# A change to a kernel

A Trainium2 kernel in Tile. Each change is traced through the code before it is run; then its result is given, and at the end why.

## The reference

~~~python
import numpy as np
import jax
import jax.numpy as jnp
def _softmax(x, axis=-1):
    return jax.nn.softmax(x, axis=axis)
def _gelu(x):
    return jax.nn.gelu(x, approximate=True)
def _silu(x):
    return jax.nn.silu(x)
def _sigmoid(x):
    return jax.nn.sigmoid(x)
def _layernorm(x, axis=-1, eps=1e-05):
    m = jnp.mean(x, axis=axis, keepdims=True)
    v = jnp.var(x, axis=axis, keepdims=True)
    return (x - m) / jnp.sqrt(v + eps)
def _scatter_add(tgt, idx, src, axis=0):
    return tgt.at[idx].add(src)
def _segment_sum(src, seg, n):
    return jax.ops.segment_sum(src, seg, n)
kernel_name = 'mk_gnn_resnorm_d1_gnn_r8_f15b8b'
def setup_inputs(seed: int=0):
    np.random.seed(seed)
    _w = jnp.asarray
    def _rec_inputs():
        import jax
        import jax.numpy as jnp
        _gk = jax.random.key(seed)
        x = -0.0002117 + 1 * jax.random.normal(jax.random.fold_in(_gk, 1), (6250, 256), jnp.float32)
        src = jax.random.randint(jax.random.fold_in(_gk, 2), (100000,), 0, 6250, jnp.int32)
        dst = jnp.minimum((6250 * jax.random.uniform(jax.random.fold_in(_gk, 3), (100000,)) ** 2.0).astype(jnp.int32), 49999)
        _o = jnp.argsort(dst, stable=True)
        src = src[_o]
        dst = dst[_o]
        return (x, src, dst)
    x, src, dst = _rec_inputs()
    def _L0_gnn_setup():
        import jax, jax.numpy as jnp
        import numpy as np
        N_NODES = 12500
        N_EDGES = 200000
        NFEAT, NHID, NCLASS = (256, 512, 256)
        def _init_params(key):
            ks = jax.random.split(key, 8)
            s = 0.02
            p = {'W1a': jax.random.normal(ks[0], (NFEAT, NHID), jnp.float32) * s, 'b1a': jnp.zeros((NHID,), jnp.float32), 'W1b': jax.random.normal(ks[1], (NHID, NHID), jnp.float32) * s, 'b1b': jnp.zeros((NHID,), jnp.float32), 'W2a': jax.random.normal(ks[2], (NHID, NHID), jnp.float32) * s, 'b2a': jnp.zeros((NHID,), jnp.float32), 'W2b': jax.random.normal(ks[3], (NHID, NCLASS), jnp.float32) * s, 'b2b': jnp.zeros((NCLASS,), jnp.float32), 'eps1': jnp.zeros((), jnp.float32), 'eps2': jnp.zeros((), jnp.float32)}
            return p
        def _gin_agg(h, src, dst, eps, n_nodes):
            agg = jax.ops.segment_sum(h[src], dst, num_segments=n_nodes)
            return (1.0 + eps) * h + agg
        key = jax.random.key(seed)
        kx, ke, kp = jax.random.split(key, 3)
        x = jax.random.normal(kx, (N_NODES, NFEAT), jnp.float32)
        edge_index = jax.random.randint(ke, (2, N_EDGES), 0, N_NODES, jnp.int64)
        inp = {'x': x, 'edge_index': edge_index}
        inp.update(_init_params(kp))
        return inp
    _L0_gnn_all = _L0_gnn_setup()
    _L0_gnn_in = {k: v for k, v in _L0_gnn_all.items() if k in ('W1a', 'b1a', 'W1b', 'b1b', 'W2a', 'b2a', 'W2b', 'b2b', 'eps1', 'eps2')}
    del _L0_gnn_all
    return {'x': x, 'src': src, 'dst': dst, 'L0_gnn_W1a': _L0_gnn_in['W1a'], 'L0_gnn_b1a': _L0_gnn_in['b1a'], 'L0_gnn_W1b': _L0_gnn_in['W1b'], 'L0_gnn_b1b': _L0_gnn_in['b1b'], 'L0_gnn_W2a': _L0_gnn_in['W2a'], 'L0_gnn_b2a': _L0_gnn_in['b2a'], 'L0_gnn_W2b': _L0_gnn_in['W2b'], 'L0_gnn_b2b': _L0_gnn_in['b2b'], 'L0_gnn_eps1': _L0_gnn_in['eps1'], 'L0_gnn_eps2': _L0_gnn_in['eps2']}
def reference(x, src, dst, L0_gnn_W1a, L0_gnn_b1a, L0_gnn_W1b, L0_gnn_b1b, L0_gnn_W2a, L0_gnn_b2a, L0_gnn_W2b, L0_gnn_b2b, L0_gnn_eps1, L0_gnn_eps2):
    import jax
    import jax.numpy as jnp
    def _L0_gnn_ref(x, edge_index, W1a, b1a, W1b, b1b, W2a, b2a, W2b, b2b, eps1, eps2):
        import jax, jax.numpy as jnp
        import numpy as np
        N_NODES = 12500
        N_EDGES = 200000
        NFEAT, NHID, NCLASS = (256, 512, 256)
        def _init_params(key):
            ks = jax.random.split(key, 8)
            s = 0.02
            p = {'W1a': jax.random.normal(ks[0], (NFEAT, NHID), jnp.float32) * s, 'b1a': jnp.zeros((NHID,), jnp.float32), 'W1b': jax.random.normal(ks[1], (NHID, NHID), jnp.float32) * s, 'b1b': jnp.zeros((NHID,), jnp.float32), 'W2a': jax.random.normal(ks[2], (NHID, NHID), jnp.float32) * s, 'b2a': jnp.zeros((NHID,), jnp.float32), 'W2b': jax.random.normal(ks[3], (NHID, NCLASS), jnp.float32) * s, 'b2b': jnp.zeros((NCLASS,), jnp.float32), 'eps1': jnp.zeros((), jnp.float32), 'eps2': jnp.zeros((), jnp.float32)}
            return p
        def _gin_agg(h, src, dst, eps, n_nodes):
            agg = jax.ops.segment_sum(h[src], dst, num_segments=n_nodes)
            return (1.0 + eps) * h + agg
        src, dst = (edge_index[0], edge_index[1])
        n = x.shape[0]
        h = _gin_agg(x, src, dst, eps1, n)
        h = jax.nn.relu(h @ W1a + b1a)
        h = jax.nn.relu(h @ W1b + b1b)
        h = _gin_agg(h, src, dst, eps2, n)
        h = jax.nn.relu(h @ W2a + b2a)
        out = h @ W2b + b2b
        return out
    edge_index = jnp.stack([src, dst])
    x = _layernorm(x + _L0_gnn_ref(x, edge_index, L0_gnn_W1a, L0_gnn_b1a, L0_gnn_W1b, L0_gnn_b1b, L0_gnn_W2a, L0_gnn_b2a, L0_gnn_W2b, L0_gnn_b2b, L0_gnn_eps1, L0_gnn_eps2), axis=-1)
    return x
~~~

## The kernel

This version passes the check below. Parts that the changes do not touch are left out, as marked.

~~~python
import math
from contextlib import ExitStack
import concourse.bass as bass
import concourse.tile as tile
from concourse import mybir
from concourse.masks import make_identity
from concourse._compat import with_exitstack
F32 = mybir.dt.float32
I32 = mybir.dt.int32
F16 = mybir.dt.float16
BF16 = mybir.dt.bfloat16
AF = mybir.ActivationFunctionType
ALU = mybir.AluOpType
AX = mybir.AxisListType
P = 128
EPS_LN = 1e-5
GRP = 20
PARTS = 4
SLOTS = 32
BURST = 4
PIECES = 6
HEAVY = (6, 5)
# ... lines 23 to 29 stand in the diff
ACCS = 8
LAG = 7
BLOCKS = 2
BANKS = 8
BANK = 512
SPREAD = 5.0
TILES = 2
# ... lines 37 to 45 left out
def span(N, E, e, n, sigmas, extra=0):
    per = E * E / (2.0 * N * e)
    root = (sigmas + math.sqrt(sigmas * sigmas + 4 * n)) / 2
    return root * root / per + 1 + extra
def counted(N, E, tiles):
    def node(e):
        return N * min((e + deviation(e, E)) / E, 1.0) ** 2
    total = 0
    while (
        node((total + PARTS) * P) < tiles * P
        and span(N, E, (total + PARTS) * P, P, SIGMAS) <= W
    ):
        total += PARTS
    taken, at = [], 0
    for n in (8, 4, 2, 1):
        a = at
        while at + n <= total and span(N, E, (at + n) * P, n * P, SIGMAS) <= W:
            at += n
        if at > a:
            taken.append((a, at, n))
    return total, taken
def steps(N, E, taken, tiles):
    def reached(c):
        return N * min((c * P + deviation(c * P, E)) / E, 1.0) ** 2
    todo = sorted(((c, n) for a, b, n in taken for c in range(a, b, n)), reverse=True)
    return todo, [
        max(i for i, (c, n) in enumerate(todo) if reached(c + n) >= t * P) for t in range(tiles)
    ]
def lowest_from(N, E, nodes, chunks):
    c = 0
    while c < chunks and N * max((c * P - deviation(c * P, E)) / E, 0.0) ** 2 < nodes:
        c += 1
    return c
def places(N, E, c, chunks):
    def node(e, side):
        return N * min(max((e + side * deviation(e, E)) / E, 0.0), 1.0) ** 2
# ... lines 82 to 94 left out
def spread(groups, N, E, work, dense):
# ... lines 96 to 100 left out
    low, high = 0.0, max(per) + work / sum(chunks)
    for _ in range(60):
        level = (low + high) / 2
        if sum(n * max(level - p, 0.0) for n, p in zip(chunks, per)) < work:
            low = level
# ... lines 106 to 126 left out
):
    nc = tc.nc
    N, D = x.shape
    E = src.shape[0]
    H = w1a.shape[1]
    KD, KH = D // P, H // P
    NT = -(-N // P)
    NCH = -(-E // P)
    NC, taken = counted(N, E, HEAVY[0])
    STEPS, END = steps(N, E, taken, HEAVY[0])
# ... lines 137 to 140 left out
    NG = len(groups)
# ... lines 142 to 153 left out
    const = ctx.enter_context(tc.tile_pool(name="const", bufs=1))
    dram = ctx.enter_context(tc.tile_pool(name="dram", bufs=1, space=bass.MemoryType.DRAM))
    h1 = dram.tile([N, H], F32, name="h1")
# ... lines 157 to 176 left out
    numbers = const.tile([P, NT * W], mybir.dt.float16, name="numbers")
    nc.gpsimd.iota(numbers, pattern=[[1, NT * W]], base=0, channel_multiplier=0,
                   allow_small_or_imprecise_dtypes=True)
    members = {}
    for g, (c0, h) in enumerate(groups):
# ... lines 182 to 189 left out
        for number in (1, 2)
# ... lines 191 to 210 left out
    def together(first, others):
        for o in others:
            tc.add_manual_dep(first.ins, o.ins.name, SYNC, reason="together")
# ... lines 214 to 218 left out
    with tc.tile_pool(name="prep", bufs=2) as prep, tc.tile_pool(
        name="prepp", bufs=2, space=bass.MemoryType.PSUM
    ) as prepp:
        first = prep.tile([P, P], F32, tag="first", name="first", bufs=1)
# ... lines 223 to 249 left out
        def load(a, to, c0):
            m = min(P, NCH - c0)
            raw = prep.tile([P, P], I32, tag="raw", name="raw", bufs=8)
            if c0 + m > full:
                nc.vector.memset(raw, 0)
                m1 = full - c0
                if m1:
                    nc.sync.dma_start(
                        raw[:m1], a[c0 * P : full * P].rearrange("(c e) -> c e", e=P)
                    )
                nc.sync.dma_start(
                    raw[m1 : m1 + 1, :rest], a[full * P :].rearrange("(c e) -> c e", c=1)
                )
            else:
                nc.sync.dma_start(
                    raw[:m], a[c0 * P : (c0 + m) * P].rearrange("(c e) -> c e", e=P)
                )
            rawf = prep.tile([P, P], F32, tag="rawf", name="rawf", bufs=4)
            nc.vector.tensor_copy(rawf[:m], raw[:m])
            tp = prepp.tile([P, P], F32, tag="tp", name="tp")
            nc.tensor.transpose(tp[:, :m], rawf[:m, :], ident[:m, :m])
            nc.vector.tensor_copy(to[:, c0 : c0 + m], tp[:, :m])
        at_first = sorted({c // P * P for i in range(PIECES) for c, _ in pieces[1][i][1]})
        for c0 in at_first:
# ... lines 274 to 276 left out
        for c0 in range(0, NCH, P):
            load(dst, dsti, c0)
        for c0 in range(0, NCH, P):
# ... lines 280 to 295 left out
        for g0, g1 in runs:
# ... lines 297 to 301 left out
            for j in range(PARTS):
                at = slice(j * SLOTS, (j + 1) * SLOTS)
# ... lines 304 to 326 left out
        wb = prep.tile([P, NG], I32, tag="wb", name="wb", bufs=1)
        nc.vector.tensor_scalar(wb, basei, P - 1, None, op0=ALU.bitwise_and)
        own = prep.tile([P, NG], F32, tag="own", name="own", bufs=1)
        nc.vector.scalar_tensor_tensor(own, wb, part, tb, op0=ALU.is_gt, op1=ALU.add)
# ... lines 331 to 356 left out
        room = prep.tile([P, 2, NG], F32, tag="room", name="room", bufs=1)
        nc.vector.tensor_tensor(room[:, 0, :], tb, lowest, op=ALU.subtract)
        nc.vector.tensor_tensor(room[:, 1, :], highest, most, op=ALU.subtract)
        nc.vector.tensor_reduce(worst[:, 2:4], room, axis=AX.X, op=ALU.min)
# ... lines 361 to 363 left out
        cp = prepp.tile([P, NC], F32, tag="cp", name="cp", bufs=1)
        nc.tensor.matmul(cp, first, dstf[:, :NC], start=True, stop=True)
        for a, b, n in taken:
            nc.vector.tensor_tensor(
                near[:, a:b].rearrange("p (s c) -> p s c", c=n),
                dstf[:, a:b].rearrange("p (s c) -> p s c", c=n),
                cp[:, a:b].rearrange("p (s c) -> p s c", c=n)[:, :, 0:1].to_broadcast(
# ... lines 371 to 375 left out
        nc.vector.tensor_scalar(start, start, RING * P - 1, None, op0=ALU.bitwise_and)
        nc.vector.tensor_reduce(worst[:, 4:5], near, axis=AX.X, op=ALU.max)
        nc.vector.tensor_reduce(worst[:, 5:6], near, axis=AX.X, op=ALU.min)
        nc.vector.tensor_scalar(bad[:, 4:5], worst[:, 4:5], float(W - 1), None, op0=ALU.is_gt)
        nc.vector.tensor_scalar(bad[:, 5:6], worst[:, 5:6], 0.0, None, op0=ALU.is_lt)
        ends = [STEPS[e][0] for e in END] + [NC]
        assert HEAVY[0] == HEAVY[1] or ends[HEAVY[1]] >= NC2
        for t in range(HEAVY[0]):
# ... lines 384 to 390 left out
        if NC > EXACT:
            apart = prep.tile([P, NC - EXACT], F32, tag="apart", name="apart", bufs=1)
            nc.vector.tensor_tensor(apart, dstf[:, EXACT:NC], dstf[:, : NC - EXACT], op=ALU.subtract)
            j = slice(7 + HEAVY[0], 8 + HEAVY[0])
            nc.vector.tensor_reduce(worst[:, j], apart, axis=AX.X, op=ALU.min)
            nc.vector.tensor_scalar(bad[:, j], worst[:, j], 1.0, None, op0=ALU.is_lt)
        if HEAVY[0] > RING:
            j = slice(8 + HEAVY[0], 9 + HEAVY[0])
            nc.vector.tensor_reduce(worst[:, j], dstf[:, LOW:NC], axis=AX.X, op=ALU.min)
            nc.vector.tensor_scalar(
                bad[:, j], worst[:, j], float((HEAVY[0] - RING) * P), None, op0=ALU.is_lt
            )
        fp = prepp.tile([1, 9 + HEAVY[0]], F32, tag="fp", name="fp", bufs=1)
        nc.tensor.matmul(fp, ones, bad, start=True, stop=True)
        fsum = prep.tile([1, 1], F32, tag="fsum", name="fsum", bufs=1)
        nc.vector.tensor_reduce(fsum, fp, axis=AX.X, op=ALU.add)
        nc.vector.tensor_copy(flag, fsum)
    e1 = const.tile([P, 2], F32, name="e1")
# ... lines 409 to 424 stand in the diff
        nc.scalar.dma_start(b1a_s, b1a.rearrange("(k p) -> p k", p=P))
        nc.scalar.dma_start(b2a_s, b2a.rearrange("(k p) -> p k", p=P))
    b1b_s = const.tile([P, H], F32, name="b1b_s")
    nc.scalar.dma_start(b1b_s, b1b.partition_broadcast(P))
    lneps = const.tile([P, 1], F32, name="lneps")
    nc.vector.memset(lneps, EPS_LN)
    def rows(t):
        return min(P, N - t * P)
    def thirds(to, of):
        nc.scalar.copy(to[0], of)
        nc.vector.tensor_tensor(of, of, to[0], op=ALU.subtract)
        nc.scalar.copy(to[1], of)
        nc.vector.tensor_tensor(to[2], of, to[1], op=ALU.subtract)
    def norm(pool, y, m, r):
# ... lines 439 to 446 left out
        o = pool.tile([P, D], F32, tag="o", name="o", bufs=3)
# ... lines 448 to 451 left out
    def ordered(ctx):
        odram = ctx.enter_context(
            tc.tile_pool(name="odram", bufs=1, space=bass.MemoryType.DRAM)
        )
        ctx.enter_context(tc.manual_schedule())
        ranges = [range(k, min(k + RANGE, NT)) for k in range(0, NT, RANGE)]
        kept = [
            odram.tile([len(ranges), P, RANGE, n * P], F16, name=f"kept{i}")
# ... lines 460 to 466 stand in the diff
                return range(lo[g] if number == 1 else max(lo[g], tiles), hi[g] + 1)
            first_use, last_use = {}, {}
            for k, g in enumerate(order):
                for t in reach(g):
                    first_use.setdefault(t, k)
                    last_use[t] = k
            heavy = list(range(tiles))
            ts = [t for t in range(tiles, NT) if last_use[t] < len(order) - 1]
            tail = [t for t in range(tiles, NT) if last_use[t] == len(order) - 1]
            blocks = [l[i : i + TILES] for l in (heavy, ts, tail) for i in range(0, len(l), TILES)]
            kk = width // P
            edge = ctx.enter_context(tc.tile_pool(name=f"edge{number}", bufs=3))
            dense = ctx.enter_context(tc.tile_pool(name=f"dense{number}", bufs=2))
            psum = ctx.enter_context(
                tc.tile_pool(name=f"psum{number}", bufs=1, space=bass.MemoryType.PSUM)
# ... lines 482 to 489 left out
            if number == 2:
                late = edge.tile([P, PIECES * BURST * D], F32, name="late", bufs=1)
                places.append(late)
            sels = {}
            once = number == 1
            left = {
                t: (0 if t >= tiles else 1 if once else len(ranges)) for t in range(NT)
            }
            turned = {}
            uses = {t: 0 for t in range(NT)}
            for g in order:
                for t in reach(g):
                    uses[t] += 1
            def whole(ts):
                return sum(rows(t) == P for t in ts)
            def seed(ts):
                while len(held) >= ACCS:
                    if not blockwise.todo:
                        due(all=True)
                    assert blockwise.todo
# ... lines 510 to 512 left out
                a = edge.tile([P, TILES, width], F32, tag="acc", name="acc", bufs=ACCS)
                n = whole(ts)
                if n:
                    nc.sync.dma_start(
                        a[:, :n, :],
                        table[ts[0] * P : (ts[0] + n) * P, :].rearrange("(k p) d -> p k d", p=P),
# ... lines 519 to 527 left out
            def select(g):
                if g in sels:
                    return
                c0, h = groups[g]
# ... lines 532 to 603 left out
            def block(ts):
# ... lines 605 to 617 left out
                zt = dense.tile([P, kk, TILES * P], F32, tag="zt", name="zt")
                for i, t in enumerate(ts):
                    m = rows(t)
                    pt = place(kk * P, whole=True)
                    a = acc.pop(t)
                    for k in range(kk):
# ... lines 624 to 626 left out
                    def turn(ap, t=t, i=i, m=m):
                        to = zt[:, :, i * P : i * P + m]
                        ap = ap.rearrange("p (k j) -> p k j", j=P)[:, :, :m]
                        if t in turned:
                            nc.vector.tensor_tensor(to, ap, turned[t][:, :, :m], op=ALU.add)
# ... lines 632 to 636 left out
                    yield 0.11 * kk
                while pending:
                    yield None
                ht = dense.tile([P, KH, TILES * P], F32, tag="ht", name="ht")
                for f in range(KH):
                    ph = place(TILES * P, whole=True)
                    for k in range(kk):
                        nc.tensor.matmul(
                            ph[0][:, :nb], wa[:, k, f * P : (f + 1) * P], zt[:, k, :nb],
                            start=(k == 0), stop=(k == kk - 1),
                        )
                    result(ph, lambda ap, f=f: nc.scalar.activation(
                        ht[:, f, :nb], ap[:, :nb], AF.Relu, bias=ba[:, f : f + 1]
                    ))
                    yield 0.00167 * kk * nb
                while pending:
                    yield None
                for i, t in enumerate(ts):
                    m = rows(t)
                    po = place(wide, whole=True)
                    for f in range(KH):
                        nc.tensor.matmul(
                            po[0][:m], ht[:, f, i * P : i * P + m], wb[:, f, :],
                            start=(f == 0), stop=(f == KH - 1),
                        )
                    result(po, lambda ap, t=t, m=m, i=i: finish(dense, t, m, ap, i, early))
                    yield 0.00167 * KH * wide
# ... lines 664 to 675 stand in the diff
                            xr[:, :n, :],
                            table[ks[0] * P : (ks[0] + n) * P, :].rearrange("(k p) d -> p k d", p=P),
                        )
                    if n < len(ks):
                        nc.sync.dma_start(xr[: rows(ks[n]), n, :], table[ks[n] * P : N, :])
                    units.append((ks, n, xr))
                return units
            def pieces_of(units):
# ... lines 684 to 690 stand in the diff
                        b = min(a + at_once, n)
                        thirds([xp[:, i, a:b, :] for i in range(3)], xr[:, a:b, :])
                    if n < len(ks):
                        m = rows(ks[n])
                        thirds([xp[:m, i, n, :] for i in range(3)], xr[:m, n, :])
                    for j, k in enumerate(ks):
# ... lines 697 to 730 stand in the diff
                        nc.vector.tensor_tensor(acc[t], ap, acc[t], op=ALU.add)
                        left[t] -= 1
# ... lines 733 to 744 stand in the diff
                        ci = dense.tile([P, RANGE, m], F16, tag="ci", name="ci", bufs=3)
                        nc.sync.dma_start(ci[:, : len(ks), :], kept[1][r, :, : len(ks), :])
# ... lines 747 to 753 stand in the diff
                ready(0)
                sums = [place(n) for _ in range(kk)]
                if high:
                    more = place(kk * m, whole=True)
                for r, ks in enumerate(ranges):
                    bring(r + 2)
                    if r + 1 < len(ranges):
                        loaded[r + 1] = load(r + 1)
                    nc.sync.dma_start(
                        kept[0][r, :, : len(ks), :], at[:, ks[0] : ks[0] + len(ks), :n]
                    )
                    for j, k in enumerate(ks):
                        if j == len(ks) // 2:
# ... lines 767 to 773 stand in the diff
                                )
                                if high:
                                    nc.tensor.matmul(
                                        more[0][:, f * m : (f + 1) * m], x_,
                                        aside_[r][: rows(k), j, :],
                                        start=(k == 0 and h == 0 and f == 0),
                                        stop=(k == NT - 1 and h == 2 and f == kk - 1),
                                        skip_group_check=True,
                                    )
                        yield COLUMN * 3 * kk * (n + m)
                result = edge.tile([P, kk, n + m], F32, name="turned", bufs=1)
                todo = kk + bool(high)
                def kept_all():
                    nonlocal todo
                    todo -= 1
                    if not todo:
                        for i, t in enumerate(heavy):
                            turned[t] = result[:, :, i * P : (i + 1) * P]
                            left[t] -= 1
                for f in range(kk):
                    def keep(ap, f=f):
                        nc.scalar.copy(result[:, f, :n], ap)
                        kept_all()
                    complete(sums[f])
                    take_later(sums[f], keep)
                if high:
                    def keep_more(ap):
                        nc.scalar.copy(result[:, :, n:], ap.rearrange("p (f c) -> p f c", c=m))
                        kept_all()
# ... lines 803 to 813 stand in the diff
                spot = edge.tile([P, NC], F32, tag="spot", name="spot", bufs=1)
                nc.vector.tensor_copy(spot, si)
                nc.vector.scalar_tensor_tensor(
                    spot, spot, float(W), near, op0=ALU.mult, op1=ALU.add
                )
# ... lines 819 to 833 stand in the diff
                        ready.append((a, b, made))
                def add(c, cs):
                    nonlocal added
                    v = nc.values_load(
                        start[0:1, c : c + 1], engines=[mybir.EngineType.DVE],
                        min_val=0, max_val=RING * P - 1,
                        skip_runtime_bounds_check_because="it is taken modulo RING * P",
                    )
                    to = at[:, :, bass.ds(v, W)]
                    nc.vector.tensor_tensor(
                        to, cs.rearrange("p (k w) -> p k w", w=W), to, op=ALU.add
                    )
                    added += 1
                def step():
                    c, n = todo.pop(0)
                    pc = place(NT * W)
                    for i in range(n):
                        a, b, made = ready.pop(0)
# ... lines 852 to 854 left out
                        if i < n - 1:
                            yield STEP
                    complete(pc)
                    take_later(pc, lambda ap: add(c, ap))
                    yield STEP + ADD
# ... lines 860 to 864 left out
                def set_aside():
                    m = (tiles - RING) * P
                    nc.vector.tensor_tensor(
                        at[:, :, :W], at[:, :, RING * P :], at[:, :, :W], op=ALU.add
                    )
                    for r, ks in enumerate(ranges):
                        here = at[:, ks[0] : ks[0] + len(ks), :m]
                        nc.sync.dma_start(kept[1][r, :, : len(ks), :], here)
                        later(3, lambda here=here: clear(here))
                        yield 0.3
                for _ in range(AHEAD):
                    make()
                yield 3.0
                for k in range(0, NT, 7):
                    nc.vector.memset(at[:, k : k + 7, :], 0)
                    yield 1.0
                done = 0
                def advance(upto):
                    nonlocal done
                    while done < upto:
                        done += 1
                        yield from step()
                apart = sum(c >= LOW for c, n in STEPS)
                if tiles > RING:
                    first = END[RING] + 1
                    assert first < apart
                    yield from advance(first)
                    away = set_aside()
                    for i in range(apart - first):
                        yield from advance(first + i + 1)
                        if added >= first and 2 * i >= apart - first:
                            yield next(away, 0.0)
                    while added < first:
                        yield 0.0
                    yield from away
                    while cleared < len(ranges):
                        yield 0.0
# ... lines 902 to 908 stand in the diff
                    self.credit = 0.0
                    self.todo = []
                    self.hands = hands
                    self.over = []
                def step(self):
                    for w in self.todo[: self.hands]:
                        if w not in self.over:
                            cost = next(w, self)
                            if cost is self:
                                self.over.append(w)
                            elif cost is not None:
                                self.credit -= cost
                                break
                    while self.todo and self.todo[0] in self.over:
                        self.over.remove(self.todo.pop(0))
                def pump(self):
                    self.credit = min(self.credit + self.rate, 4.0)
                    first = True
                    while self.credit > 0 and self.hands == 1 or self.credit > 0 and first:
                        first = False
# ... lines 929 to 932 left out
            unseeded = [b for b in blocks if b[0] >= tiles]
            waiting = list(blocks)
            if number == 2:
                for i in range(PIECES):
                    gathered[i] = gather(number, i, table, width, *places)
            for b in blocks:
                if b[0] < tiles:
                    seed(b)
            due(all=True)
            select(order[0])
            select(order[1])
            blockwise = Queue(4.0, BLOCKS)
            work = COLUMN * 3 * tiles * NT * width
            if number == 1:
                work += 8.0 + STEP * NC + ADD * len(STEPS)
                aside = counting()
            else:
                aside = products()
            rates = spread(
                groups[BEGIN[number - 1] :], N, E, PACES[number - 1] * work, 0.00167 * KH * (width + wide)
            )
# ... lines 954 to 960 stand in the diff
            for k, g in enumerate(order):
                while unseeded and (
                    first_use[unseeded[0][0]] <= k + (2 if groups[g][1] == 1 else 1)
# ... lines 964 to 969 stand in the diff
                sel, to = sels.pop(g)
                parts = [[c for c, b in members[g] if b == i] for i in range(PARTS)]
                while upto < len(pieces[number]) and pieces[number][upto][0] == g:
                    rows_, reads = gathered.pop(upto)
                    for j, (c, b) in enumerate(pieces[number][upto][1]):
                        mm = nc.tensor.matmul(
                            pm[0][b * SLOTS : (b + 1) * SLOTS],
                            sel[:, c - c0, :], rows_[:, j, :],
# ... lines 978 to 982 left out
                    gathered[upto + PIECES] = gather(number, upto + PIECES, table, width, *places)
                    for c, b in pieces[number][upto][1]:
# ... lines 985 to 988 left out
                def add_group(ap, g=g, to=to, parts=parts):
                    split = edge.tile([P, width], F32, tag="split", name="split", bufs=3)
                    used = SLOTS * sum(1 for p in parts if p)
                    nc.scalar.copy(split[:used], ap[:used])
                    def add(ap):
                        for t in reach(g):
                            nc.vector.scalar_tensor_tensor(
                                acc[t], ap, mask[:, t - lo[g], g : g + 1], acc[t],
                                op0=ALU.mult, op1=ALU.add,
                            )
                            uses[t] -= 1
                    def unite():
                        pu = place(width, whole=True)
                        nc.tensor.matmul(
                            pu[0], to[:used], split[:used], start=True, stop=True
                        )
                        take_later(pu, add)
                    later(2, unite)
                complete(pm)
                take_later(pm, add_group)
                if k + 2 < len(order):
# ... lines 1010 to 1019 stand in the diff
            h = dense.tile([P, H], F32, tag="h1r", name="h1r", bufs=3)
            nc.vector.tensor_tensor(h[:m], po[:m], b1b_s[:m], op=ALU.add)
            nc.scalar.activation(h[:m], h[:m], AF.Relu)
            nc.scalar.dma_start(h1[t * P : t * P + m, :], h[:m])
        def conclude1(dense, ts, early):
            return iter(())
        def prepare2(dense, ts):
            n = sum(rows(t) == P for t in ts)
            r = dense.tile([P, TILES, D], F32, tag="r", name="r")
            if n:
                nc.sync.dma_start(
                    r[:, :n, :],
                    x[ts[0] * P : (ts[0] + n) * P, :].rearrange("(k p) d -> p k d", p=P),
                )
            mv = dense.tile([P, TILES, 2], F32, tag="mv", name="mv")
            if n < len(ts):
                nc.sync.dma_start(r[: rows(ts[n]), n, :], x[ts[n] * P : N, :])
                nc.vector.memset(mv, 0.0)
            return r, mv
        def finish2(dense, t, m, po, i, early):
            r, mv = early
            y = r[:, i, :]
            nc.vector.tensor_tensor(y[:m], po[:m], y[:m], op=ALU.add)
            nc.vector.tensor_tensor(y[:m], y[:m], b2b_s[:m], op=ALU.add)
            st = dense.tile([P, 6], F32, tag="st", name="st", bufs=3)
            nc.vector.bn_stats(st[:m], y[:m])
            nc.vector.bn_aggr(mv[:m, i, :], st[:m])
        def conclude2(dense, ts, early):
            r, mv = early
            n = len(ts)
            sd = dense.tile([P, TILES], F32, tag="sd", name="sd")
            nc.scalar.activation(sd[:, :n], mv[:, :n, 1], AF.Sqrt, bias=lneps)
            yield 0.5
            rs = dense.tile([P, TILES], F32, tag="rs", name="rs")
            nc.vector.reciprocal(rs[:, :n], sd[:, :n])
            for i, t in enumerate(ts):
                m = rows(t)
# ... lines 1057 to 1059 left out
                )
                if m < P:
                    nc.sync.dma_start(out[t * P : N, :], r[:m, i, :])
            n = sum(rows(t) == P for t in ts)
            if n:
                nc.sync.dma_start(
                    out[ts[0] * P : (ts[0] + n) * P, :].rearrange("(k p) d -> p k d", p=P),
# ... lines 1067 to 1076 stand in the diff
            tc.tile_pool(name="gdram", bufs=1, space=bass.MemoryType.DRAM)
# ... lines 1078 to 1083 stand in the diff
        before = edge.tile([P, P], F32, name="before", bufs=1)
        nc.gpsimd.memset(before, 1.0)
        nc.gpsimd.affine_select(
            out=before, in_=before, pattern=[[-1, P]], compare_op=ALU.is_gt, fill=0.0,
            base=0, channel_multiplier=1,
        )
        spare = edge.tile([P, 1], F32, name="spare", bufs=1)
        nc.vector.tensor_scalar(spare, part, float(N + 1), None, op0=ALU.add)
        to = edge.tile([P, NCP], F32, name="to", bufs=1)
# ... lines 1093 to 1097 left out
        move = edge.tile([P, NCP], F32, name="move", bufs=1)
        nc.vector.tensor_scalar(move, to, -1.0, spare, op0=ALU.mult, op1=ALU.add)
        add_to = edge.tile([P, NCP], I32, name="add_to", bufs=1)
        zeros = edge.tile([P, 1600], F32, name="zeros", bufs=1)
        nc.vector.memset(zeros, 0.0)
        def zero(acc, width):
            flat = acc.rearrange("(p r) d -> p (r d)", p=P)
            total = ROWS // P * width
# ... lines 1106 to 1108 left out
        def zero_spare(acc, width):
            n = ROWS - N
            for r in range(0, n, P):
                m = min(P, n - r)
                nc.scalar.dma_start(acc[N + r : N + r + m, :], zeros[:m, :width])
        zero_spare(acc1[0], D)
        for a in acc1[1:]:
            zero(a, D)
        for t in range(NT):
            m = rows(t)
            r = dense.tile([P, D], F32, tag="r", name="r", bufs=3)
            nc.sync.dma_start(r[:m], x[t * P : t * P + m, :])
            s = dense.tile([P, D], F32, tag="seed1", name="seed1", bufs=3)
            nc.vector.tensor_scalar(s[:m], r[:m], e1[:m, 0:1], None, op0=ALU.mult)
            nc.sync.dma_start(acc1[0][t * P : t * P + m, :], s[:m])
        for a in acc2[1:]:
            zero(a, H)
        zero_spare(acc2[0], H)
        def aggregate(ctx, table, width, accs, find_rows):
            edge = ctx.enter_context(tc.tile_pool(name=f"gsums{width}", bufs=2))
            psum = ctx.enter_context(
                tc.tile_pool(name=f"gsump{width}", bufs=1, space=bass.MemoryType.PSUM)
# ... lines 1131 to 1134 left out
            def gather(c0):
                if c0 >= NCH:
                    return
                g = edge.tile([P, GGRP, width], F32, tag="g", name="g")
# ... lines 1139 to 1197 left out
        def mlp(ctx, accs, width, wa, ba, wb, wide, finish):
            psum = ctx.enter_context(
                tc.tile_pool(name=f"gmlp{width}", bufs=4, space=bass.MemoryType.PSUM)
            )
            kk = width // P
# ... lines 1203 to 1249 left out
        def finish1(r, m, po):
# ... lines 1251 to 1258 left out
        def finish2(r, m, po):
# ... lines 1260 to 1303 left out
~~~

## The check

Each version is built for the chip and then run in the instruction-level simulator with its race detector on. The run must end, and the outputs must be finite and agree with the reference within bounds. A version can fail by a data race, a semaphore race, a deadlock, NaN or inf, wrong values, a read of memory that it has not written, or a refusal by the build. The simulator fills memory that was never written with NaN and refuses most reads of bytes that still belong to an earlier tile. Tile gives a tile its slot at its first write; tiles of one tag take their slots in the order in which the code first writes them, while other ready work may be reordered; a deadlock over slots is found when the kernel is built. The race detector takes semaphore waits and drains, with what follows from them, as order. Queue order serves between TensorE's matmuls and transposes, except in the row-tile case below; on another engine it does not order a compute instruction's write after an earlier compute instruction's read, whatever the distance. It also counts as data races, when nothing orders them, two engines on one PSUM bank and 32-partition quadrant, reads included; two matmuls from different row tiles of one tiling mode into one bank and quadrant; and two Pool instructions in which different Q7 cores both read or both write the same 16 partitions, the cores being counted from each operand's start partition. A wait on an engine's compute instruction covers its earlier compute instructions. Most reads of SBUF or PSUM bytes last written under another tensor's name are refused, padding included.

## Change 1, to the kernel above

~~~diff
--- before.py
+++ after.py
@@ -23,7 +23,7 @@
 RING = 4
 W = 10
 RANGE = 4
-PACES = (1.4, 1.4)
+PACES = (1.15, 1.4)
 STEP = 0.6
 ADD = 0.5
 AHEAD = 4
@@ -409,16 +409,21 @@
     nc.scalar.dma_start(e1[:, 0:1], eps1.partition_broadcast(P))
     nc.scalar.dma_start(e1[:, 1:2], eps2.partition_broadcast(P))
     nc.vector.tensor_scalar(e1, e1, 1.0, None, op0=ALU.add)
-    def weight(pool, w, kk, width, name):
+    def weight(pool, queue, w, kk, width, name):
         t = pool.tile([P, kk, width], F32, name=name)
-        (nc.scalar if pool is const else nc.sync).dma_start(t, w.rearrange("(k p) f -> p k f", p=P))
+        queue.dma_start(t, w.rearrange("(k p) f -> p k f", p=P))
         return t
     def second(pool):
         t = pool.tile([P, D], F32, name="b2b_s")
         nc.sync.dma_start(t, b2b.partition_broadcast(P))
-        return weight(pool, w2a, KH, H, "w2a_s"), weight(pool, w2b, KH, D, "w2b_s"), t
-    w1a_s = weight(const, w1a, KD, H, "w1a_s")
-    w1b_s = weight(const, w1b, KH, H, "w1b_s")
+        return (
+            weight(pool, nc.sync, w2a, KH, H, "w2a_s"), weight(pool, nc.sync, w2b, KH, D, "w2b_s"), t
+        )
+    def first_two(pool):
+        return (
+            weight(pool, nc.scalar, w1a, KD, H, "w1a_s"),
+            weight(pool, nc.scalar, w1b, KH, H, "w1b_s"),
+        )
     b1a_s = const.tile([P, KH], F32, name="b1a_s")
     b2a_s = const.tile([P, KH], F32, name="b2a_s")
     with nc.allow_non_contiguous_dma(reason="biases, one value per partition"):
@@ -460,7 +465,57 @@
             for i, n in enumerate((min(RING, HEAVY[0]), HEAVY[0] - RING)) if n > 0
         ]
         AWAY = max(HEAVY[1] - RING, 0)
-        def layer(number, ctx, table, width, scale, wa, ba, wb, wide, prepare, finish, conclude):
+        COLS = RING * P + W
+        PAIR = RANGE // 2
+        LATE = HEAVY[1] * P
+        sizes = [PAIR * H * 2, 3 * PAIR * H, RANGE * LATE]
+        shared = ctx.enter_context(tc.tile_pool(name="shared", bufs=1))
+        room = shared.tile(
+            [P, max(NT * COLS, 4 * sizes[0] + 4 * sizes[1] + 2 * sizes[2])], F16, name="room"
+        )
+        at = room[:, : NT * COLS].rearrange("p (k c) -> p k c", c=COLS)
+        def shelf(i, n):
+            a = 4 * sum(sizes[:i]) + n * sizes[i]
+            return room[:, a : a + sizes[i]]
+        fetched, counts_of, cut = {}, {}, {}
+        def pair_of(r, u):
+            ks = ranges[r][u * PAIR : (u + 1) * PAIR]
+            return ks, min(len(ks), max(N // P - ks[0], 0)) if ks else 0
+        def fetch_rows(r):
+            for u in range(2):
+                ks, n = pair_of(r, u) if r < len(ranges) else ((), 0)
+                if not ks:
+                    continue
+                xr = shelf(0, r % 2 * 2 + u).bitcast(F32).rearrange("p (k d) -> p k d", d=H)
+                if n:
+                    nc.sync.dma_start(
+                        xr[:, :n, :],
+                        h1[ks[0] * P : (ks[0] + n) * P, :].rearrange("(k p) d -> p k d", p=P),
+                    )
+                if n < len(ks):
+                    nc.sync.dma_start(xr[: rows(ks[n]), n, :], h1[ks[n] * P : N, :])
+                fetched[r, u] = xr
+        def fetch_counts(r):
+            if r < len(ranges):
+                n = len(ranges[r])
+                first = min(RING, HEAVY[1])
+                ci = shelf(2, r % 2).rearrange("p (k c) -> p k c", c=LATE)
+                nc.sync.dma_start(ci[:, :n, : first * P], kept[0][r, :, :n, : first * P])
+                if AWAY:
+                    nc.sync.dma_start(ci[:, :n, first * P :], kept[1][r, :, :n, : AWAY * P])
+                counts_of[r] = ci
+        def cut_pair(r, u):
+            if (r, u) in fetched:
+                xr = fetched.pop((r, u))
+                xp = shelf(1, r % 2 * 2 + u).bitcast(BF16)
+                xp = xp.rearrange("p (h k d) -> p h k d", h=3, d=H)
+                for j, k in enumerate(pair_of(r, u)[0]):
+                    m = rows(k)
+                    thirds([xp[:m, i, j, :] for i in range(3)], xr[:m, j, :])
+                    cut[k] = xp[:m, :, j, :]
+        def layer(
+            number, ctx, table, width, scale, wa, ba, wb, wide, prepare, finish, conclude, ahead
+        ):
             tiles = HEAVY[number - 1]
             order = list(range(BEGIN[number - 1], NG))
             def reach(g):
@@ -664,12 +719,11 @@
                 while pending:
                     yield None
                 yield from conclude(dense, ts, early)
-            UNIT = RANGE if number == 1 else RANGE // 2
             def load(r):
                 units = []
-                for u in range(0, len(ranges[r]), UNIT):
-                    ks = ranges[r][u : u + UNIT]
-                    xr = dense.tile([P, UNIT, width], F32, tag="xr", name="xr", bufs=2 if once else 3)
+                for u in range(0, len(ranges[r]), RANGE):
+                    ks = ranges[r][u : u + RANGE]
+                    xr = dense.tile([P, RANGE, width], F32, tag="xr", name="xr", bufs=2)
                     n = min(len(ks), N // P - ks[0])
                     if n:
                         nc.sync.dma_start(
@@ -684,7 +738,7 @@
                 found = {}
                 for ks, n, xr in units:
                     xp = dense.tile(
-                        [P, 3, UNIT, width], BF16, tag="xp", name="xp", bufs=2 * RANGE // UNIT
+                        [P, 3, RANGE, width], BF16, tag="xp", name="xp", bufs=2
                     )
                     at_once = max(2 * P // width * 2, 1)
                     for a in range(0, n, at_once):
@@ -697,34 +751,22 @@
                         found[k] = xp[: rows(k), :, j, :]
                 return found
             def products():
-                turns = [(r, t) for r in range(len(ranges)) for t in heavy]
-                loaded, cut, factors = {}, {}, {}
-                first = min(RING, tiles)
-                def fetch(r):
-                    if r >= len(ranges) or r in loaded:
-                        return
-                    loaded[r] = load(r)
-                    n = len(ranges[r])
-                    ci = dense.tile([P, RANGE, tiles * P], F16, tag="ci", name="ci", bufs=2)
-                    nc.sync.dma_start(ci[:, :n, : first * P], kept[0][r, :, :n, : first * P])
-                    if tiles > RING:
-                        nc.sync.dma_start(ci[:, :n, first * P :], kept[1][r, :, :n, : AWAY * P])
-                    factors[r] = ci
-                fetch(0)
                 yield 0.0
-                for i, (r, t) in enumerate(turns):
+                for i, (r, t) in enumerate([(r, t) for r in range(len(ranges)) for t in heavy]):
                     if t == heavy[0]:
-                        fetch(r + 1)
-                    for k in (r, turns[min(i + 2, len(turns) - 1)][0]):
-                        if k not in cut:
-                            cut[k] = pieces_of(loaded[k])
-                    ci = factors[r]
+                        fetch_counts(r + 1)
+                        fetch_rows(r + 2)
+                    if t == heavy[min(1, tiles - 1)]:
+                        cut_pair(r + 1, 0)
+                    if t == heavy[min(3, tiles - 1)]:
+                        cut_pair(r + 1, 1)
+                    ci = counts_of[r]
                     ks = ranges[r]
                     pm = place(width)
                     for j, k in enumerate(ks):
                         for h in range(3):
                             nc.tensor.matmul(
-                                pm[0], ci[: rows(k), j, t * P : (t + 1) * P], cut[r][k][:, h, :],
+                                pm[0], ci[: rows(k), j, t * P : (t + 1) * P], cut[k][:, h, :],
                                 start=(j == 0 and h == 0), stop=(j == len(ks) - 1 and h == 2),
                             )
                     def add_product(ap, t=t):
@@ -733,12 +775,12 @@
                     complete(pm)
                     take_later(pm, add_product)
                     yield COLUMN * 3 * len(ks) * width
-            def turned_products(at):
+            def turned_products():
                 low, high = heavy[:RING], heavy[RING:]
                 n, m = len(low) * P, len(high) * P
                 assert kk * m <= BANK
                 loaded = {0: load(0)}
-                cut, aside_ = {}, {}
+                cut_, aside_ = {}, {}
                 def bring(r):
                     if high and r < len(ranges):
                         ks = ranges[r]
@@ -747,7 +789,7 @@
                         aside_[r] = ci
                 def ready(r):
                     if r < len(ranges):
-                        cut[r] = pieces_of(loaded.pop(r))
+                        cut_[r] = pieces_of(loaded.pop(r))
                 bring(0)
                 bring(1)
                 yield 0.0
@@ -767,7 +809,7 @@
                             ready(r + 1)
                         for f in range(kk):
                             for h in range(3):
-                                x_ = cut[r][k][:, h, f * P : (f + 1) * P]
+                                x_ = cut_[r][k][:, h, f * P : (f + 1) * P]
                                 nc.tensor.matmul(
                                     sums[f][0], x_, at[: rows(k), k, :n],
                                     start=(k == 0 and h == 0), stop=(k == NT - 1 and h == 2),
@@ -803,11 +845,9 @@
                     take_later(more, keep_more)
             def counting():
                 assert tiles <= 2 * RING
-                room = RING * P + W
-                at = edge.tile([P, NT, room], F16, tag="at", name="at", bufs=1)
                 si = edge.tile([P, NC], I32, tag="si", name="si", bufs=1)
                 nc.vector.tensor_scalar(si, srcs[:, :NC], P - 1, None, op0=ALU.bitwise_and)
-                low = edge.tile([P, NC], F32, tag="low", name="low", bufs=1)
+                low = edge.tile([P, NC], F16, tag="low", name="low", bufs=1)
                 nc.vector.tensor_copy(low, si)
                 si = edge.tile([P, NC], I32, tag="si", name="si", bufs=1)
                 nc.vector.tensor_scalar(si, srcs[:, :NC], 7, None, op0=ALU.arith_shift_right)
@@ -819,15 +859,23 @@
                 todo = list(STEPS)
                 tomake = [c + i for c, n in todo for i in range(n)]
                 ready = []
+                firsts = {}
+                assert NC % AHEAD == 0
                 added = 0
                 def make():
                     if tomake:
                         c = tomake.pop(0)
-                        a = edge.tile([P, P], F16, tag="ca", name="ca", bufs=AHEAD + 2)
+                        if c // AHEAD not in firsts:
+                            a = edge.tile([P, AHEAD, P], F16, tag="ca", name="ca", bufs=4)
+                            c0 = c // AHEAD * AHEAD
+                            nc.vector.tensor_tensor(
+                                a, numbers[:, :P].unsqueeze(1).to_broadcast([P, AHEAD, P]),
+                                low[:, c0 : c0 + AHEAD].unsqueeze(2).to_broadcast([P, AHEAD, P]),
+                                op=ALU.is_equal,
+                            )
+                            firsts[c // AHEAD] = a
                         b = edge.tile([P, NT * W], F16, tag="cb", name="cb", bufs=AHEAD + 2)
-                        nc.vector.tensor_scalar(
-                            a, numbers[:, :P], low[:, c : c + 1], None, op0=ALU.is_equal
-                        )
+                        a = firsts[c // AHEAD][:, c % AHEAD, :]
                         made = nc.vector.tensor_scalar(
                             b, numbers, spot[:, c : c + 1], None, op0=ALU.is_equal
                         )
@@ -902,7 +950,7 @@
                 yield from advance(len(STEPS))
                 while added < len(STEPS):
                     yield 0.0
-                yield from turned_products(at)
+                yield from turned_products()
             class Queue:
                 def __init__(self, rate, hands=1):
                     self.rate = rate
@@ -954,7 +1002,7 @@
             beside = Queue(rates[0])
             beside.todo.append(aside)
             if number == 2:
-                for _ in range(12):
+                for _ in range(10):
                     beside.step()
             both = (blockwise, beside)
             upto = 0
@@ -964,6 +1012,8 @@
                     or len(held) < ACCS and first_use[unseeded[0][0]] <= k + 5
                 ):
                     seed(unseeded.pop(0))
+                if k >= len(order) - 4 and ahead and not beside.todo:
+                    ahead.pop(0)()
                 c0, h = groups[g]
                 beside.rate = rates[k]
                 pm = place(width)
@@ -1010,10 +1060,14 @@
                     n = len(members[order[k + 1]])
                     later(n // 2 if n > PARTS else 0, lambda k=k: select(order[k + 2]))
             while any(q.todo for q in both) or waiting:
+                if ahead and not beside.todo:
+                    ahead.pop(0)()
                 for q in both:
                     q.step()
                     tick()
             due(all=True)
+            for a in ahead:
+                a()
         def prepare1(dense, ts):
             return None
         def finish1(dense, t, m, po, i, early):
@@ -1067,10 +1121,21 @@
                     r[:, :n, :],
                 )
         with ExitStack() as inner:
-            layer(1, inner, x, D, e1[:, 0:1], w1a_s, b1a_s, w1b_s, H, prepare1, finish1, conclude1)
+            w1a_s, w1b_s = first_two(inner.enter_context(tc.tile_pool(name="first", bufs=1)))
+            ahead = [
+                lambda: (fetch_rows(0), fetch_counts(0)), lambda: fetch_rows(1),
+                lambda: None, lambda: cut_pair(0, 0), lambda: cut_pair(0, 1),
+            ]
+            layer(
+                1, inner, x, D, e1[:, 0:1], w1a_s, b1a_s, w1b_s, H, prepare1, finish1, conclude1,
+                ahead,
+            )
         with ExitStack() as inner:
             w2a_s, w2b_s, b2b_s = second(inner.enter_context(tc.tile_pool(name="second", bufs=1)))
-            layer(2, inner, h1[:, :], H, e1[:, 1:2], w2a_s, b2a_s, w2b_s, D, prepare2, finish2, conclude2)
+            layer(
+                2, inner, h1[:, :], H, e1[:, 1:2], w2a_s, b2a_s, w2b_s, D, prepare2, finish2,
+                conclude2, [],
+            )
     def general(ctx):
         ctx.enter_context(tc.manual_schedule())
         gdram = ctx.enter_context(
@@ -1078,6 +1143,7 @@
         )
         edge = ctx.enter_context(tc.tile_pool(name="gedge", bufs=3))
         dense = ctx.enter_context(tc.tile_pool(name="gdense", bufs=2))
+        w1a_s, w1b_s = first_two(ctx.enter_context(tc.tile_pool(name="gfirst", bufs=1)))
         w2a_s, w2b_s, b2b_s = second(ctx.enter_context(tc.tile_pool(name="gsecond", bufs=1)))
         acc1 = [gdram.tile([ROWS, D], F32, name=f"acc1_{k}") for k in range(NACC)]
         acc2 = [gdram.tile([ROWS, H], F32, name=f"acc2_{k}") for k in range(NACC)]
~~~

### Trace

**1. The diff in order.**
- `PACES[0]` goes from 1.4 to 1.15, so layer 1's side work is spread more thinly.
- `weight` takes a queue; `w1a_s` and `w1b_s` leave `const` for the pool `first` (or `gfirst`).
- `room` is one F16 tile shared by both layers. `at` is one view of it; the shelves for rows, thirds and counts are another. New helpers include `fetch_rows`, `fetch_counts` and `cut_pair`.
- `load` and `pieces_of` lose `UNIT`. `products` uses the shelves, and its `xr`, `xp` and `ci` tiles go.
- `turned_products` reads the outer `at`; `cut_` is a rename.
- `low` becomes F16. `ca` becomes `[P, 4, P]` with 4 slots, one compare per four chunks.
- Layer 2 takes 10 early steps instead of 12.
- `ahead` callbacks run near the end of layer 1.

**2. Shelf geometry.** N = 6250, so NT = 49, with 13 ranges. COLS = 522, and `at` needs 49·522 = 25578 elements. `sizes` = [2048, 3072, 2560]. Rows take 0..8191, thirds 8192..20479, counts 20480..25599. The total of 25600 exceeds 25578, so `room` is 25600 elements or 51200 bytes. As F32, 2048 halfwords are 1024 words = 2·512. As BF16, 3072 = 3·2·512. Counts are 4·640. All starts are multiples of 4 bytes. Every view carries one tile's name, so a read under another name does not arise.

**3. Space.** Layer 2 gains 51200 bytes. It loses the first weights (4096 + 8192), three `xr` of 4096, four `xp` of 6144 and two `ci` of 5120: 12288 + 12288 + 24576 + 10240 = 59392. Layer 2 therefore shrinks. In layer 1, `at` grows by 44 bytes and `ca` from 6·256 to 4·1024, which is 2560 more, less 2·NC bytes for `low`. That growth is about 2 KiB; the total cannot be formed from the printed lines.

**4. The `ca` change.** Does a group of four survive until its last matmul? `total` grows by `PARTS` = 4, so NC is a multiple of 4, and `assert NC % AHEAD == 0` guards it. The runs of 8, 4, 2 and 1 are taken upwards from 0, so boundaries fall at multiples of the larger size. In descending steps such as 263, 262, 261, 260, the first creates group 65 and the rest reuse it. A step of 8 uses two aligned groups. Production runs about four chunks ahead, touching at most two groups, while slot reuse lies four groups back. The matmul that reads the old slot is already issued. Values 0..127 are exact in F16, and the compare is a two-input VectorE operation on SBUF with broadcast inputs. Legal.

**5. `first` pool.** Both weights are loaded before layer 1's pools open and are released with `inner`. `general` opens `gfirst` before its uses. No user is left without a definition in the printed code.

**6. Reuse of `at` by the shelves.** Could `fetch_rows(0)` overwrite counts still needed? It requires `not beside.todo`, and the queue pops the generator only when exhausted. By then the last matmul of `turned_products` and every `kept[0]` store are issued; `set_aside` and its clears finished earlier through `while cleared < len(ranges)`. The DMA's write-after-read waits come from Tile's tracking on the same tile. A full DMA semaphore count means landed data, as the Trainium skill's page "DMA: Bandwidth & Descriptors" states, and tracked waits use it.

**7. Layer 2, by trips.** `ahead` supplies rows 0 and 1, counts 0 and thirds 0.
- r = 0, t = 0: fetch counts 1 (slot 1) and rows 2 (slots 0 and 1, whose old rows are already cut). t = 1 and t = 3: cut range 1 from the rows `ahead` fetched.
- r = 6: counts 7 go over counts 5, rows 8 over rows 6, which were cut at r = 5. Thirds 7 go over thirds 5, whose matmuls were issued in r = 5.
- r = 11: `fetch_rows(13)` is skipped and range 12 is cut. `pair_of(12, 0)` gives [48], n = 0, so 106 rows load by the tail line; `pair_of(12, 1)` is empty. The matmul reads `rows(48)` = 106 partitions.
- r = 12: `fetch_counts(13)` does nothing and `cut_pair(13, …)` finds no key.
Counts: `first` = 4 gives 512 columns, `AWAY` = 1 gives 128, together 640. No unwritten shelf bytes are read.

**8. Is h1 written before `fetch_rows(0)` reads it?** This is the sharpest point. The rows are tiles 0..3, heavy in layer 1, and their blocks need `turned[t]`, set only after the side work ends. `ahead` tests only `not beside.todo` and `k >= len(order) - 4`. If the side work ended in the last groups or in the closing loop, the DMA would be issued before `finish1` writes h1, and Tile could not order a later write first.

**9. Estimate.** Six tiles hold 768 nodes, √(768/6250) ≈ 0.35 of the edges, about 264 of 782 chunks, leaving about 520. Taking COLUMN as one column at 2.4 GHz, the side work is about 95 + 8 + 158 + 78 ≈ 340, times 1.15 ≈ 390. Dense work is about 5.1 per tile, from 0.22 to 0.64 per chunk. The level is near 1.2, so the last chunks give about 0.55 each. The slack of 51, less some 6 of unlisted yields, puts the end about 75 chunks before the finish.

**10. Where is `len(order) - 4`?** Late chunks span about 16 nodes each (8 edges per node), and a part has 32 slots, so two chunks plus deviation do not fit. Late groups have one chunk per part, four chunks in all. The trigger stands about 16 chunks from the end, leaving roughly 60 chunks. Three heavy blocks cost about 11 each against a blockwise rate of 4.0, so they should be issued well before. `fetch_rows(1)` comes a group later and needs tiles 4..7, of which 6 and 7 are early. The pump's left-out lines keep this an estimate.

**11. Remaining reads.** `fetch_rows(2)` and later come in layer 2, after all `finish1` stores are issued. `cut_pair(0, …)` comes after its fetch in list order, and leftovers run in `for a in ahead`. Ten initial steps instead of 12 only shift progress. Thirds write through ScalarE and VectorE as before, under tracked dependencies.

**12. Weighing.** No certain fault appears. The riskiest access is the early h1 read, closed by `k >= len(order) - 4` together with the pace estimate; if it failed, it would be a read of unwritten memory. Next is layer 1's 2 KiB growth. The forecast is a pass.

Verdict before the run: it passes the check (chance of passing: 77 in 100).

### Result

The version produced NaN or inf.

~~~text
NonfiniteError: h1_60 has 131072 nan elements, 100%
~~~

## Trying a fix

Step 8 found this fault. The 131072 elements are 2·128·512, one two-tile row read by `fetch_rows` from `h1`, and 100% means no `finish1` store was issued. Neither `not beside.todo` nor `len(order) - 4` implies those stores, so both early calls need the stores themselves as their condition.

~~~diff
--- before.py
+++ after.py
@@ -479,4 +479,7 @@
             return room[:, a : a + sizes[i]]
         fetched, counts_of, cut = {}, {}, {}
+        stored_h1 = set()
+        def rows_stored():
+            return all(t in stored_h1 for ks in ranges[:2] for t in ks)
         def pair_of(r, u):
             ks = ranges[r][u * PAIR : (u + 1) * PAIR]
@@ -1013,5 +1016,5 @@
                 ):
                     seed(unseeded.pop(0))
-                if k >= len(order) - 4 and ahead and not beside.todo:
+                if k >= len(order) - 4 and ahead and not beside.todo and rows_stored():
                     ahead.pop(0)()
                 c0, h = groups[g]
@@ -1061,5 +1064,5 @@
                     later(n // 2 if n > PARTS else 0, lambda k=k: select(order[k + 2]))
             while any(q.todo for q in both) or waiting:
-                if ahead and not beside.todo:
+                if ahead and not beside.todo and rows_stored():
                     ahead.pop(0)()
                 for q in both:
@@ -1076,4 +1079,5 @@
             nc.scalar.activation(h[:m], h[:m], AF.Relu)
             nc.scalar.dma_start(h1[t * P : t * P + m, :], h[:m])
+            stored_h1.add(t)
         def conclude1(dense, ts, early):
             return iter(())
~~~

Every early callback now follows the issued stores of tiles 0 to 7, so Tile sees a write before each read. Callbacks that never become ready run after the closing loop and `due(all=True)`, when all `finish1` calls are made. No tile or byte is added, and the stores precede the waiting `nc.sync` loads in the code, so no cycle arises. The remaining risk is a second fault in the shelves of layer 2, which the NaN hid. Chance of passing: 80 in 100.

The patched version passed the check.

The pass confirms that the early `h1` reads were the fault and that no second one showed; the patched version was not run on a chip. The two gates and `stored_h1` cure it. "no `finish1` store was issued" holds only for the two tiles read. `rows_stored()` waits for tiles 0 to 7 even where `fetch_rows(0)` needs only 0 to 3, so a per-callback test would suffice. Neither gate was tested alone, and the message does not tell at which gate the read came too early.

## Why change 1 failed

The deciding rule is that dependencies follow the order in which accesses are traced: a read traced before its write receives no dependency on it. Before the change `products` made its own first load with `fetch(0)`, in layer 2, after layer 1's closing loop and `due(all=True)`.

A chip would be harmed as well (not run): old DRAM contents would be cut into thirds and multiplied, and `products` does not fetch ranges 0 and 1 again.

The trace in hindsight. Step 8 posed the right question, and steps 9 and 10 closed it with an estimate: "about 75 chunks before the finish" and "issued well before". Those figures assumed that the side work spends its allotted rate, and the heavy blocks their queue's rate of 4.0, without stalls. The printed code does not promise this. `self.credit = min(self.credit + self.rate, 4.0)` discards surplus credit, and `while added < first` and `while pending` make generators wait.

Step 8 had also named the closing loop, and its printed lines leave the hole open: `if ahead and not beside.todo:` stands before `q.step()` and never looks at `blockwise.todo` or `waiting`.

Step 7's "No unwritten shelf bytes are read" checked only that the shelves are filled, not that their source rows exist. Step 12 took the pace estimate together with `k >= len(order) - 4` as closing the hole; neither orders the store before the load. The layer 1 space growth that it ranked second did no harm: the patched version keeps it and passes.

To carry over. When a prefetch of a DRAM intermediate is moved into the phase that produces it, list which tiles it reads and find a line that puts each tile's store earlier in the traced code; a pacing estimate is not such a line.
